# A change to a kernel

A Trainium2 kernel in raw Bass for eight cores. Each change is traced through the code before it is run; then its result is given, and at the end why.

## The inputs

From the reference program:

~~~python
kernel_name = 'mk_recurrent_d1_jaxref_1024_fc2cca'
def setup_inputs(seed: int = 0):
    np.random.seed(seed)
    _w = jnp.asarray
    def _L0_attn_setup():
        import jax, jax.numpy as jnp
        import numpy as np
        import math
        NUM_RFS = 1024
        DIM = 1024
        OUT_DIM = 1024
        B, S = (4, 2048)
        def _rfs(xw, ab, AB, gs):
            dot_products = jnp.einsum('...d,rd->...r', xw, ab[:, None] * gs)
            correction = (0.5 * jnp.sum(xw * xw, axis=-1))[..., None] * (ab * ab)
            return 1.0 / math.sqrt(NUM_RFS) * AB * jnp.exp(dot_products - correction)
        key = jax.random.key(seed)
        k1, k2, k3, k4 = jax.random.split(key, 4)
        x = jax.random.normal(k1, (B, S, DIM), dtype=jnp.float32) * 0.03
        input_weights = jax.random.normal(k2, (OUT_DIM, DIM), dtype=jnp.float32) * 0.03
        xis = jax.random.uniform(k3, (NUM_RFS,), dtype=jnp.float32) * 0.5
        proj_matrix = jax.random.normal(k4, (NUM_RFS, DIM), dtype=jnp.float32)
        return {'x': x, 'input_weights': input_weights, 'xis': xis, 'proj_matrix': proj_matrix}
    _L0_attn_in = _L0_attn_setup()
    def _L0_ffn_setup():
        import jax, jax.numpy as jnp
        import numpy as np
        D_IN, D_HID = (1024, 4096)
        def _ternary(key, shape):
            return jax.random.randint(key, shape, -1, 2).astype(jnp.float32)
        def _tlin(x, w, s):
            return jnp.einsum('bsi,oi->bso', x, w) * s
        key = jax.random.key(seed)
        ks = jax.random.split(key, 12)
        inv = lambda fan: 1.0 / np.sqrt(fan).astype(np.float32)
        return {'x': jax.random.normal(ks[0], (4, 2048, D_IN), dtype=jnp.float32), 'w1_w': _ternary(ks[1], (D_HID, D_IN)), 'w1_s': jax.random.uniform(ks[2], (D_HID,), dtype=jnp.float32) * inv(D_IN), 'w2_w': _ternary(ks[3], (D_HID, D_IN)), 'w2_s': jax.random.uniform(ks[4], (D_HID,), dtype=jnp.float32) * inv(D_IN), 'h1_w': _ternary(ks[5], (D_HID, D_HID)), 'h1_s': jax.random.uniform(ks[6], (D_HID,), dtype=jnp.float32) * inv(D_HID), 'h2_w': _ternary(ks[7], (D_HID, D_HID)), 'h2_s': jax.random.uniform(ks[8], (D_HID,), dtype=jnp.float32) * inv(D_HID), 'w3_w': _ternary(ks[9], (D_IN, D_HID)), 'w3_s': jax.random.uniform(ks[10], (D_IN,), dtype=jnp.float32) * inv(D_HID)}
    _L0_ffn_in = _L0_ffn_setup()
    _d = {
        "L0_attn_x": _L0_attn_in["x"],
        "L0_attn_input_weights": _L0_attn_in["input_weights"],
        "L0_attn_xis": _L0_attn_in["xis"],
        "L0_attn_proj_matrix": _L0_attn_in["proj_matrix"],
        "L0_ffn_w1_w": _L0_ffn_in["w1_w"],
        "L0_ffn_w1_s": _L0_ffn_in["w1_s"],
        "L0_ffn_w2_w": _L0_ffn_in["w2_w"],
        "L0_ffn_w2_s": _L0_ffn_in["w2_s"],
        "L0_ffn_h1_w": _L0_ffn_in["h1_w"],
        "L0_ffn_h1_s": _L0_ffn_in["h1_s"],
        "L0_ffn_h2_w": _L0_ffn_in["h2_w"],
        "L0_ffn_h2_s": _L0_ffn_in["h2_s"],
        "L0_ffn_w3_w": _L0_ffn_in["w3_w"],
        "L0_ffn_w3_s": _L0_ffn_in["w3_s"],
    }
    _x0 = _d["L0_attn_x"]
    _d["L0_attn_x"] = jax.random.normal(jax.random.fold_in(jax.random.key(seed), 1), (4, 4096, 1024), dtype=_x0.dtype)
    del _x0
    return _d
~~~

## The kernel

This version passes the check below. Parts that the changes do not touch are left out, as marked.

~~~python
import contextlib
from collections import deque
import numpy as np
import concourse.bass as bass
import concourse.mybir as mybir
from concourse.bass_utils import run_bass_kernel_spmd
F32 = mybir.dt.float32
BF16 = mybir.dt.bfloat16
AF = mybir.ActivationFunctionType
ALU = mybir.AluOpType
T = 2048
N = 512
TS = 2 * N
NS = T // TS
D = 1024
H = 4096
R = 1024
LN32 = float(np.log(np.sqrt(1024.0)))
EPS = 1e-5
PLAIN = (4, 0)
class Ctr:
    def __init__(self, nc, stack, name):
        self.sem = stack.enter_context(nc.semaphore(name))
        self.n = 0
    def inc(self, instr, k=1):
        instr.then_inc(self.sem, k)
        self.n += k
        return (self, self.n)
def build_nc():
# ... lines 30 to 33 left out
    v = nc.vector
    sc = nc.scalar
    xT = nc.dram_tensor("xT", [D, T], F32, kind="ExternalInput").ap()
    projT = nc.dram_tensor("projT", [D, R], F32, kind="ExternalInput").ap()
    iwT = nc.dram_tensor("iwT", [D, R], F32, kind="ExternalInput").ap()
    w12p = nc.dram_tensor("w12p", [32, 128, 2048], F32, kind="ExternalInput").ap()
    h1p = nc.dram_tensor("h1p", [16, 4, 128, 2048], F32, kind="ExternalInput").ap()
    h2p = nc.dram_tensor("h2p", [16, 4, 128, 2048], F32, kind="ExternalInput").ap()
    w3p = nc.dram_tensor("w3p", [4, 4, 128, 2048], F32, kind="ExternalInput").ap()
    colp = nc.dram_tensor("colp", [128, 144], F32, kind="ExternalInput").ap()
    y = nc.dram_tensor("y", [D, T], F32, kind="ExternalOutput").ap()
    spill = {}
    for s_ in range(NS):
        for nm in ("h1", "h2"):
            for op in ("M3", "M6"):
                spill[s_, nm, op] = nc.dram_tensor(f"spill{s_}{nm}{op}", [128, 14, N], BF16,
                                                   kind="Internal").ap()
    xn_hbm = nc.dram_tensor("xn_hbm", [128, 16 * N], BF16, kind="Internal").ap()
    s_hbm = nc.dram_tensor("s_hbm", [128, 16, N], F32, kind="Internal").ap()
    with contextlib.ExitStack() as stack:
        E = stack.enter_context
        blk = E(nc.sbuf_tensor("blk", [128, 10, 16 * N], BF16)).ap()
        wring = E(nc.sbuf_tensor("wring", [128, 8, 2048], BF16)).ap()
        tmp = E(nc.sbuf_tensor("tmp", [128, 4, N], F32)).ap()
        stg = E(nc.sbuf_tensor("stg", [128, 4, N], BF16)).ap()
        eb = E(nc.sbuf_tensor("eb", [128, 2, N], BF16)).ap()
        cols = E(nc.sbuf_tensor("cols", [128, 144], F32)).ap()
        bias_w = E(nc.sbuf_tensor("bias_w", [128, 8], F32)).ap()
        bias_f = E(nc.sbuf_tensor("bias_f", [128, 8], F32)).ap()
        ab_neg = E(nc.sbuf_tensor("ab_neg", [128, 8], F32)).ap()
        ab_sq = E(nc.sbuf_tensor("ab_sq", [128, 8], F32)).ap()
        ones_d = E(nc.sbuf_tensor("ones_d", [128, 128], BF16)).ap()
        ones_h = E(nc.sbuf_tensor("ones_h", [128, 128], BF16)).ap()
        c_eps = E(nc.sbuf_tensor("c_eps", [128, 1], F32)).ap()
        ab_col = cols[:, 0:8]
        w1s_c = cols[:, 8:40]
        w2s_c = cols[:, 40:72]
        h1s_c = cols[:, 72:104]
        h2s_c = cols[:, 104:136]
        w3s_c = cols[:, 136:144]
        def kt(b, k):
            return blk[:, b, k * N:(k + 1) * N]
        def wide(b):
            return blk[:, b, :].rearrange("p (j c) -> p j c", j=8)
        def f32b(b):
            return blk[:, b, :].bitcast(F32).rearrange("p (j c) -> p j c", j=8)
        p = [E(nc.psum_tensor(f"pb{i}", [128, N], F32)).ap() for i in range(8)]
        cT = Ctr(nc, stack, "cT")
        cV = Ctr(nc, stack, "cV")
        cS = Ctr(nc, stack, "cS")
        cG = Ctr(nc, stack, "cG")
        d_col = Ctr(nc, stack, "d_col")
        d_x = [Ctr(nc, stack, f"d_x{i}") for i in range(8)]
        d_w = [Ctr(nc, stack, f"d_w{i}") for i in range(8)]
        d_stg = [Ctr(nc, stack, f"d_stg{i}") for i in range(4)]
        d_rel = {op: Ctr(nc, stack, f"d_rel{op}") for op in ("M3", "M6")}
        d_xn = Ctr(nc, stack, "d_xn")
        d_iw = Ctr(nc, stack, "d_iw")
        d_pj = Ctr(nc, stack, "d_pj")
        d_xf = [Ctr(nc, stack, f"d_xf{i}") for i in range(16)]
        d_y = [Ctr(nc, stack, f"d_y{i}") for i in range(8)]
        d_s = Ctr(nc, stack, "d_s")
        waited = {}
        def need(eng, *toks):
            for tok in toks:
                if tok is None:
                    continue
                ctr, val = tok
                key = (id(eng), id(ctr))
                if val <= 0 or waited.get(key, 0) >= val:
                    continue
                eng.wait_ge(ctr.sem, val)
                waited[key] = val
        def V(fn, *toks):
            need(v, (cV, cV.n), *toks)
            return cV.inc(fn())
        def S(fn, *toks):
            need(sc, (cS, cS.n), *toks)
            return cS.inc(fn())
        def G(fn, *toks):
            need(g, (cG, cG.n), *toks)
            return cG.inc(fn())
        def now(ctr):
            return (ctr, ctr.n)
        banks = deque((i, None) for i in range(8))
        def take_bank():
            i, tok = banks.popleft()
            need(t, tok)
            return i
        def free_bank(i, tok):
            banks.append((i, tok))
        def mm_group(bk, pairs, onto=False, late_ops={}):
            n = len(pairs)
            ii = None
            for i, (lhs, rhs) in enumerate(pairs):
                need(t, *late_ops.get(i, ()))
                ii = t.matmul(p[bk], lhs, rhs, start=(not onto and i == 0), stop=(i == n - 1),
                              skip_group_check=onto)
            return cT.inc(ii)
        plan = []
        for s_ in range(NS):
            for i in range(32):
                plan.append(("L", (s_, "w12", i, 0), w12p[i]))
                if i % 2 == 1 and i // 2 >= PLAIN[s_]:
                    plan.append(("S", (s_, "w12", i // 2, "sum"), None))
            for nm, src, nr in (("h1", h1p, 16), ("h2", h2p, 16), ("w3", w3p, 4)):
                for r in range(nr):
                    for q in range(4):
                        plan.append(("L", (s_, nm, r, ("a21", "a22", "a11", "a12")[q]), src[r, q]))
                    for q in ("s2", "s5", "s1"):
                        plan.append(("S", (s_, nm, r, q), None))
        plan = deque(plan)
        free_slots = deque((i, ()) for i in range(8))
        slots = {}
        def pump(most=8):
            while plan and free_slots and most:
                most -= 1
                kind, key, src = plan.popleft()
                slot, toks = free_slots.popleft()
                if kind == "L":
                    need(g, *toks)
                    toks = d_w[slot].inc(g.dma_start(wring[:, slot, :], src), 16)
                slots[key] = (slot, toks)
        def give_slot(key, *toks):
            free_slots.append((slots[key][0], toks))
            pump()
        def wtile(key, k):
            return wring[:, slots[key][0], k * 128:(k + 1) * 128]
        col_tok = d_col.inc(sy.dma_start(cols, colp), 16)
        V(lambda: v.memset(ones_d, 1.0 / D))
        V(lambda: v.memset(ones_h, 0.5))
        ones_tok = V(lambda: v.memset(c_eps, EPS))
        need(t, V(lambda: v.memset(eb[:, 0, :], 0.0)))
        V(lambda: v.tensor_scalar_add(bias_w, ab_col, -LN32), col_tok)
        V(lambda: v.tensor_scalar_mul(ab_neg, ab_col, -1.0))
        sq_tok = V(lambda: v.tensor_mul(ab_sq, ab_col, ab_col))
        cols_ready = V(lambda: v.scalar_tensor_tensor(bias_f, ab_sq, -512.0, bias_w,
                                                      op0=ALU.mult, op1=ALU.add), sq_tok)
        ln = {}
        def ln_load(s_, th, b, *toks):
            need(g, *toks)
            xb = wide(b)
            c0 = s_ * TS + th * N
            for jj in range(4):
                ln[th, "x", jj] = d_x[th * 4 + jj].inc(
                    g.dma_start(xb[:, 2 * jj:2 * jj + 2, th * N:(th + 1) * N],
                                xT[jj * 256:(jj + 1) * 256, c0:c0 + N]
                                .rearrange("(j p) c -> p j c", p=128)), 16)
        def ln_square(th, b, bq, jj, *toks):
            js, cs = slice(2 * jj, 2 * jj + 2), slice(th * N, (th + 1) * N)
            ln[th, "sq", jj] = S(lambda: sc.activation(wide(bq)[:, js, cs], wide(b)[:, js, cs],
                                                       AF.Square), ln[th, "x", jj], *toks)
        def ln_stats(th, b, bq, jj):
            xb, xq = wide(b), wide(bq)
            cs = slice(th * N, (th + 1) * N)
            if jj == 0:
                need(t, ones_tok)
                ln[th, "banks"] = (take_bank(), take_bank())
            bm, bv = ln[th, "banks"]
            need(t, ln[th, "sq", jj])
            for j in (2 * jj, 2 * jj + 1):
                t.matmul(p[bm], ones_d, xb[:, j, cs], start=(j == 0), stop=(j == 7))
                ii = t.matmul(p[bv], ones_d, xq[:, j, cs], start=(j == 0), stop=(j == 7))
            if jj == 3:
                ln[th, "q"] = cT.inc(ii)
        def ln_mean(th, f0, f1, f2):
            bm, bv = ln[th, "banks"]
            ln[th, "f"] = (f0, f1, f2)
            a = V(lambda: v.tensor_copy(f0, p[bm]), ln[th, "q"])
            free_bank(bm, a)
            ln[th, "m2"] = S(lambda: sc.activation(f1, f0, AF.Square), a)
        def ln_var(th):
            bm, bv = ln[th, "banks"]
            f0, f1, f2 = ln[th, "f"]
            c = V(lambda: v.tensor_sub(f1, p[bv], f1), ln[th, "m2"])
            free_bank(bv, c)
            ln[th, "var"] = c
        def ln_rstd(th):
            f0, f1, f2 = ln[th, "f"]
            S(lambda: sc.activation(f2, f1, AF.Ln, bias=c_eps[:, 0:1]), ln[th, "var"], ones_tok)
            ln[th, "rstd"] = S(lambda: sc.activation(f2, f2, AF.Exp, scale=-0.5))
        def ln_center(th, b, ft, jj):
            f0 = ln[th, "f"][0]
            js, cs = slice(2 * jj, 2 * jj + 2), slice(th * N, (th + 1) * N)
            V(lambda: v.tensor_sub(ft(jj), wide(b)[:, js, cs],
                                   f0.unsqueeze(1).broadcast_to([128, 2, N])))
        def ln_divide(th, bx, ft, jj):
            f2 = ln[th, "f"][2]
            js, cs = slice(2 * jj, 2 * jj + 2), slice(th * N, (th + 1) * N)
            ln[th, "xn", jj] = V(lambda: v.tensor_mul(wide(bx)[:, js, cs], ft(jj),
                                                      f2.unsqueeze(1).broadcast_to([128, 2, N])),
                                 ln[th, "rstd"])
        def ln_extra(th):
            f2 = ln[th, "f"][2]
            V(lambda: v.scalar_tensor_tensor(eb[:, th, :], f2, 512.0 * EPS, f2,
                                             op0=ALU.mult, op1=ALU.mult), ln[th, "rstd"])
        def input_sum(xnb, bl, i, xs, toks):
            xn = wide(xnb)
            b11, b12 = xn[:, 0:4, 0:N], xn[:, 0:4, N:2 * N]
            b21, b22 = xn[:, 4:8, 0:N], xn[:, 4:8, N:2 * N]
            out = blk[:, bl["out11"] if i < 4 else bl["out22"],
                      i % 4 * 2048:(i % 4 + 1) * 2048].rearrange("p (k c) -> p k c", k=4)
            xs["M2"], xs["M5"] = b11, b22
            xs[("M1", "M4", "M3", "M7", "M6")[i]] = out
            fn, x, y_ = ((v.tensor_add, b11, b22), (v.tensor_sub, b21, b11), (v.tensor_sub, b12, b22),
                         (v.tensor_add, b21, b22), (v.tensor_add, b11, b12))[i]
            toks.append(V(lambda: fn(out, x, y_)))
        def w12_weight_sums(s_, r):
            (sa, ta_), (sb, tb_) = slots[s_, "w12", 2 * r, 0], slots[s_, "w12", 2 * r + 1, 0]
            so, toks = slots[s_, "w12", r, "sum"]
            a11, a12 = wring[:, sa, 0:N], wring[:, sa, N:2 * N]
            a21, a22 = wring[:, sb, 0:N], wring[:, sb, N:2 * N]
            out = lambda i: wring[:, so, i * N:(i + 1) * N]
            V(lambda: v.tensor_add(out(0), a21, a22), *toks, ta_, tb_)
            V(lambda: v.tensor_add(out(1), a11, a12))
            V(lambda: v.tensor_add(out(2), a11, a22))
            V(lambda: v.tensor_sub(a12, a12, a22))
            slots[s_, "w12", r, "sum"] = (so, V(lambda: v.tensor_sub(a21, a21, a11)))
        def w12_stage(s_, xnb, bl, xs, after_row, head, *toks):
            xn = wide(xnb)
            h = {"11": bl["M2"], "22": bl["M5"], "21": bl["M7"], "12": bl["M6"]}
            hv = {}
            gate_n = [0]
            def sums(i0, i1):
                rows = lambda b: blk[:, b, i0 * N:(i1 + 1) * N]
                for op, q in (("M2", "11"), ("M5", "22")):
                    ops_ready[op] = {0: [hv[q, i1 - 1]], i1: [hv[q, i1]]}
                for op, fn in (
                        ("M1", lambda: v.tensor_add(rows(bl["M1"]), rows(h["11"]), rows(h["22"]))),
                        ("M4", lambda: v.tensor_sub(rows(bl["M4"]), rows(h["21"]), rows(h["11"]))),
                        ("M3", lambda: v.tensor_sub(rows(bl["M3"]), rows(h["12"]), rows(h["22"]))),
                        ("M7", lambda: v.tensor_add(rows(h["21"]), rows(h["21"]), rows(h["22"]))),
                        ("M6", lambda: v.tensor_add(rows(h["12"]), rows(h["12"]), rows(h["11"])))):
                    if i0 == 0:
                        ops_ready[op] = {}
                    ops_ready[op][i0] = [V(fn)]
            def silu(half, row, src, tok):
                oc = half * 16 + row
                ts_ = gate_n[0] % 4
                gate_n[0] += 1
                return ts_, S(lambda: sc.activation(stg[:, ts_, :], src, AF.Silu,
                                                    scale=w1s_c[:, oc:oc + 1]),
                              tok, gate_free.get(ts_), now(d_stg[ts_]), col_tok)
            def product(q, row, ts_, a, b2, m2):
                oc = (int(q[0]) - 1) * 16 + row
                a = V(lambda: v.scalar_tensor_tensor(
                    kt(h[q], row), p[b2], w2s_c[:, oc:oc + 1], stg[:, ts_, :],
                    op0=ALU.mult, op1=ALU.mult), m2, a, *toks)
                gate_free[ts_] = a
                free_bank(b2, a)
                hv[q, row] = a
            def gate(i, th, b1, m1, b2, m2):
                row, half = i // 2, i % 2
                ts_, a = silu(half, row, p[b1], m1)
                free_bank(b1, a)
                product(str(half + 1) + str(th + 1), row, ts_, a, b2, m2)
            key = lambda i: (s_, "w12", i, 0)
            def chunk(i, th):
                cs = slice(th * N, (th + 1) * N)
                need(t, slots[key(i)][1])
                b1 = take_bank()
                m1 = mm_group(b1, [(wtile(key(i), k), xn[:, k, cs]) for k in range(8)])
                b2 = take_bank()
                m2 = mm_group(b2, [(wtile(key(i), 8 + k), xn[:, k, cs]) for k in range(8)])
                return i, th, b1, m1, b2, m2
            def head_chunks(n, th, jj, banks_):
                need(t, ln[th, "xn", jj])
                cs = slice(th * N, (th + 1) * N)
                ms = []
                for i in range(n):
                    need(t, slots[key(i)][1])
                    if jj == 0:
                        banks_.append((take_bank(), take_bank()))
                    for w in range(2):
                        for k in (2 * jj, 2 * jj + 1):
                            ii = t.matmul(p[banks_[i][w]], wtile(key(i), 8 * w + k), xn[:, k, cs],
                                          start=(k == 0), stop=(k == 7))
                        if jj == 3:
                            ms.append(cT.inc(ii))
                return [(i, th, banks_[i][0], ms[2 * i], banks_[i][1], ms[2 * i + 1])
                        for i in range(n)] if jj == 3 else None
            def row_plain(first, beside):
                ch = head(chunk, head_chunks, gate)
                for i in range(first):
                    c = ch[i] if i < len(ch) else chunk(i, 1)
                    gate(*c)
                    give_slot(key(i), c[5])
                    for w in beside.get(i, ()):
                        input_sum(xnb, bl, w, xs, xs_toks)
                    if i == 6:
                        w12_weight_sums(s_, PLAIN[s_])
                for i in range(first, 2 * PLAIN[s_]):
                    for th in range(2):
                        c = chunk(i, th)
                        gate(*c)
                    give_slot(key(i), c[5])
            def row(r):
                par = r % 2
                ta, tb = tmp[:, 2 * par, :], tmp[:, 2 * par + 1, :]
                ka, kb, ks = key(2 * r), key(2 * r + 1), (s_, "w12", r, "sum")
                def unit(bk, kw, k0, op, onto=False):
                    need(t, slots[kw][1])
                    return mm_group(bk, [(wtile(kw, k0 + k), xs[op][:, k, :]) for k in range(4)], onto)
                def plain(q):
                    kw = kb if q[0] == "2" else ka
                    cs = slice(0, N) if q[1] == "1" else slice(N, 2 * N)
                    bk = take_bank()
                    return bk, mm_group(bk, [(wtile(kw, 8 + k), xn[:, k, cs]) for k in range(8)])
                bb = take_bank()
                m = unit(bb, ks, 0, "M2")
                copy_tok = S(lambda: sc.copy(ta, p[bb]), m, t_free.get(2 * par))
                ba = take_bank()
                m = unit(ba, ks, 4, "M5")
                rr = V(lambda: v.tensor_add(ta, p[ba], ta), m, copy_tok)
                if r < 15:
                    w12_weight_sums(s_, r + 1)
                z21 = plain("21")
                bc = take_bank()
                m = unit(bc, ks, 8, "M1")
                give_slot(ks, m)
                vv = V(lambda: v.tensor_sub(ta, p[bc], ta), m, rr)
                free_bank(bc, vv)
                for i0, i1 in ((0, 3), (4, 7), (8, 11), (12, 13)):
                    if r == i1 + 1:
# ... lines 358 to 360 left out
                m = unit(bb, kb, 4, "M4", onto=True)
                g21 = silu(1, r, p[bb], m)
                z11 = plain("11")
                need(t, rr)
                m = unit(ba, ka, 0, "M3", onto=True)
                g12 = silu(0, r, p[ba], m)
                z22 = plain("22")
                product("21", r, *g21, *z21)
                after_row(r, 0)
                product("12", r, *g12, *z12)
                after_row(r, 1)
                need(t, g21[1])
                m = unit(bb, ka, 4, "M7", onto=True)
                give_slot(ka, m)
                a = V(lambda: v.tensor_add(tb, p[bb], ta), m, vv, t_free.get(2 * par + 1))
                free_bank(bb, a)
                g11 = silu(0, r, tb, a)
                t_free[2 * par + 1] = g11[1]
                need(t, g12[1])
                m = unit(ba, kb, 0, "M6", onto=True)
                give_slot(kb, m)
                a = V(lambda: v.tensor_add(ta, p[ba], ta), m)
                free_bank(ba, a)
                g22 = silu(1, r, ta, a)
                t_free[2 * par] = g22[1]
                product("11", r, *g11, *z11)
                product("22", r, *g22, *z22)
                after_row(r, 2)
            if head:
                xs, xs_toks = {}, []
                row_plain(8, {3: [0, 1], 4: [2, 3], 5: [4]})
            else:
                xs, xs_toks = xs
            need(t, *xs_toks)
            for r in range(PLAIN[s_], 16):
                row(r)
            sums(14, 15)
        gate_free = {}
        ops_ready = {}
        t_free = {}
        stg_n = [0]
        late = {}
        def weight_sums(s_, nm, r, which):
            a, b = {"s2": ("a21", "a22"), "s5": ("a11", "a12"), "s1": ("a11", "a22")}[which]
            ka, kb, ko = (s_, nm, r, a), (s_, nm, r, b), (s_, nm, r, which)
            so, toks = slots[ko]
            tok = V(lambda: v.tensor_add(wring[:, so, :], wring[:, slots[ka][0], :],
                                         wring[:, slots[kb][0], :]),
                    *toks, slots[ka][1], slots[kb][1])
            slots[ko] = (so, tok)
        def sub_in_place(s_, nm, r, a, b, *toks):
            sa, sb_ = slots[s_, nm, r, a][0], slots[s_, nm, r, b][0]
            tok = V(lambda: v.tensor_sub(wring[:, sa, :], wring[:, sa, :], wring[:, sb_, :]), *toks)
            slots[s_, nm, r, a] = (sa, tok)
        def row_group(s_, nm, r, bl, nxt, emit, edge):
            def edge_(u, m):
                edge(u, m)
                for fn in late.pop(u, ()):
                    fn()
# ... lines 420 to 422 left out
            def unit(bk, wq, op, onto=False):
                need(t, slots[key(wq)][1])
                return mm_group(bk, [(wtile(key(wq), k), kt(bl[op], k)) for k in range(16)],
                                onto, ops_ready.get(op, {}))
# ... lines 427 to 467 left out
            m = unit(ba, "a21", "M6", onto=True)
            give_slot(key("a21"), m)
            a = V(lambda: v.tensor_add(ta, p[ba], ta), m)
            free_bank(ba, a)
            t_free[2 * par] = emit("22", r, ta, a)
            if nxt:
                weight_sums(*nxt, "s1")
            edge_(6, m)
        def hidden_stage(s_, nm, bl, s_col, nxt_nm, first_tok):
# ... lines 477 to 483 left out
            def sums_out(r):
                i = 2 * (r % 2)
                a = V(lambda: v.tensor_sub(stg[:, i + 1, :], stg[:, i, :], kt(o22, r)),
                      o_tok["12", r], o_tok["22", r], now(d_stg[i + 1]))
                need(sy, a)
                d_stg[i + 1].inc(sy.dma_start(spill[s_, nm, "M3"][:, r, :], stg[:, i + 1, :]), 16)
                a = V(lambda: v.tensor_add(stg[:, i, :], stg[:, i, :], kt(o11, r)), o_tok["11", r])
                need(sy, a)
                d_stg[i].inc(sy.dma_start(spill[s_, nm, "M6"][:, r, :], stg[:, i, :]), 16)
            def sums_here(r, src):
                if r == 15:
                    fetch("M6", 2)
                    fetch("M6", 3)
                a = V(lambda: v.tensor_sub(kt(nb["M3"], r), src, kt(o22, r)),
                      o_tok["12", r], o_tok["22", r], end["u1"])
                c = V(lambda: v.tensor_add(kt(nb["M6"], r), src, kt(o11, r)), o_tok["11", r])
                gate_free[2 * (r % 2)] = c
                if r == 15:
                    ops_ready["M3"] = {0: [reload_tok["M3"]], 14: [a]}
                    ops_ready["M6"] = {0: [reload_tok["M6"]], 14: [c]}
            def emit(q, r, src, tok):
                oc = (16 if q[0] == "2" else 0) + r
                if q != "12":
                    dst = kt(bl["out" + q], r)
                    a = S(lambda: sc.activation(dst, src, AF.Gelu, scale=s_col[:, oc:oc + 1]),
                          tok, *first_tok)
                else:
                    i = 2 * (r % 2)
                    a = S(lambda: sc.activation(stg[:, i, :], src, AF.Gelu,
                                                scale=s_col[:, oc:oc + 1]),
                          tok, now(d_stg[i]), gate_free.get(i))
                o_tok[q, r] = a
                if q == "22":
                    if r < 14:
                        late[0] = [lambda: sums_out(r)]
                    else:
                        late[15 - r] = [lambda: sums_here(r, stg[:, 2 * (r % 2), :])]
                return a
            def most(b):
                return blk[:, b, 0:15 * N]
            def whole(b):
                return blk[:, b, :]
            def fetch(op, i, m=None):
                need(sy, m, *([now(d) for d in d_stg] if i == 0 else []))
                ks = slice((0, 4, 8, 11)[i], (4, 8, 11, 14)[i])
                reload_tok[op] = d_rel[op].inc(
                    sy.dma_start(blk[:, nb[op], ks.start * N:ks.stop * N].rearrange("p (k c) -> p k c", c=N),
                                 spill[s_, nm, op][:, ks, :]), 16)
            def edge_last(u, m):
                end[f"u{u}"] = m
                if 1 <= u <= 4:
                    fetch("M3", u - 1, m)
                elif u >= 5:
                    fetch("M6", u - 5, m)
                if u == 2:
                    end["s1"] = V(lambda: v.tensor_add(most(nb["M1"]), most(o11), most(o22)),
                                  m, o_tok["22", 14], o_tok["11", 14])
                elif u == 3:
                    end["s4"] = V(lambda: v.tensor_sub(most(nb["M4"]), most(o21), most(o11)),
                                  m, o_tok["21", 14])
                elif u == 6:
                    ops_ready["M2"] = {0: [o_tok["11", 14]], 15: [o_tok["11", 15]]}
                    ops_ready["M5"] = {0: [o_tok["22", 14]], 15: [o_tok["22", 15]]}
                    a = V(lambda: v.tensor_add(kt(nb["M1"], 15), kt(o11, 15), kt(o22, 15)),
                          o_tok["11", 15], o_tok["22", 15])
                    ops_ready["M1"] = {0: [end["s1"]], 15: [a]}
                    a = V(lambda: v.tensor_sub(kt(nb["M4"], 15), kt(o21, 15), kt(o11, 15)),
                          o_tok["21", 15])
                    ops_ready["M4"] = {0: [end["s4"]], 15: [a]}
                    ops_ready["M7"] = {0: [V(lambda: v.tensor_add(whole(o21), whole(o21), whole(o22)))]}
            for r in range(16):
                nxt = (s_, nm, r + 1) if r < 15 else (s_, nxt_nm, 0)
                row_group(s_, nm, r, bl, nxt, emit, edge_last if r == 15 else (lambda u, m: None))
            nb["end"] = end
            return nb
        b_x, b_q, b_xn = 7, 8, 9
        S(lambda: sc.activation(tmp[:, 0, 0:1], c_eps, AF.Ln), ones_tok)
        ln_load(0, 0, b_x)
        pump(3)
        ln_load(0, 1, b_x)
        pump()
        bl = {"M2": 0, "M5": 1, "M1": 2, "M4": 3, "M7": 4, "M3": 5, "M6": 6,
              "out11": 7, "out22": 8, "out21": 9}
        ft = [lambda jj, b=b: f32b(b)[:, 2 * jj:2 * jj + 2, :] for b in (5, 6)]
        lnf = [f32b(4)[:, i, :] for i in range(6)]
        for _ in range(24):
            t.matmul(p[7], ones_d, eb[:, 0, :], start=True, stop=True)
        for jj in range(4):
            ln_square(0, b_x, b_q, jj)
            ln_stats(0, b_x, b_q, jj)
        ln_mean(0, *lnf[0:3])
        ln_center(0, b_x, ft[0], 0)
        ln_var(0)
        ln_rstd(0)
        for jj in range(4):
            ln_square(1, b_x, b_q, jj)
        ln_center(0, b_x, ft[0], 1)
        ln_divide(0, b_xn, ft[0], 0)
        ln_divide(0, b_xn, ft[0], 1)
        def head0(chunk, head_chunks, gate):
            bk = []
            head_chunks(3, 0, 0, bk)
            ln_center(0, b_x, ft[0], 2)
            ln_divide(0, b_xn, ft[0], 2)
            head_chunks(3, 0, 1, bk)
            ln_stats(1, b_x, b_q, 0)
            ln_center(0, b_x, ft[0], 3)
            ln_divide(0, b_xn, ft[0], 3)
            head_chunks(3, 0, 2, bk)
            ln_stats(1, b_x, b_q, 1)
            ch = head_chunks(3, 0, 3, bk)
            S(lambda: sc.activation(tmp[:, 0, 0:1], c_eps, AF.Silu), ones_tok)
            ln_stats(1, b_x, b_q, 2)
            ln_stats(1, b_x, b_q, 3)
            gate(*ch[0])
            gate(*ch[1])
            ln_mean(1, *lnf[3:6])
            gate(*ch[2])
            ln_var(1)
            ln_rstd(1)
            for i in range(3, 8):
                c = chunk(i, 0)
                if i < 7:
                    ln_center(1, b_x, ft[1], i - 3)
                    ln_divide(1, b_xn, ft[1], i - 3)
                gate(*c)
            bk = []
            for jj in range(4):
                ch = head_chunks(3, 1, jj, bk)
            ln_extra(0)
            ln_extra(1)
            need(sy, ln[1, "xn", 3])
            xn_out.append(d_xn.inc(sy.dma_start(xn_hbm, blk[:, b_xn, :]), 16))
            return ch
        xn_out = []
        xn_b = b_xn
        xs_next = None
        first_toks = [[], xn_out]
        for s_ in range(NS):
            last = s_ == NS - 1
            def after_row(r, i):
                if r == 15:
                    weight_sums(s_, "h1", 0, ("s2", "s5", "s1")[i])
            w12_stage(s_, xn_b, bl, xs_next, after_row, None if s_ else head0, *first_toks[0])
            bl = hidden_stage(s_, "h1", bl, h1s_c, "h2", first_toks[1])
            end = bl.pop("end")
            bl = hidden_stage(s_, "h2", bl, h2s_c, "w3", [end["u4"], end["u5"], end["u6"]])
            end = bl.pop("end")
            fr1, fr2, fr3 = bl["out11"], bl["out22"], bl["out21"]
            w3_end = {}
            if not last:
                g_tok = {}
                fetched = {}
                def fetch_edge(u, m):
                    if u < 4:
                        j = 2 * u
                        need(g, end["u6"])
                        fetched["pj"] = d_pj.inc(
                            g.dma_start(wide(fr2)[:, j:j + 2, :], projT[j * 128:(j + 2) * 128, :]
                                        .rearrange("(j p) r -> p j r", p=128)), 16)
                    elif u == 4:
                        need(sy, end["u5"], *xn_out)
                        fetched["xn"] = d_xn.inc(sy.dma_start(blk[:, fr3, :], xn_hbm), 16)
                def emit(q, r, src, tok):
                    oc = (4 if q[0] == "2" else 0) + r
                    th = int(q[1]) - 1
                    dst = wide(fr1)[:, oc, th * N:(th + 1) * N]
                    a = S(lambda: sc.activation(dst, src, AF.Silu, scale=w3s_c[:, oc:oc + 1]),
                          tok, end["u5"])
                    g_tok[oc, th] = a
                    return a
                def edge(u, m):
                    w3_end[u] = m
                    if u == 0:
                        need(g, m)
                        w3_end["iw"] = d_iw.inc(
                            g.dma_start(wide(bl["M2"]), iwT.rearrange("(j p) r -> p j r", p=128)), 16)
                    elif u == 1:
                        ln_load(1, 0, bl["M5"], m)
                        ln_load(1, 1, bl["M5"])
                for r in range(4):
                    row_group(s_, "w3", r, bl, (s_, "w3", r + 1) if r < 3 else None, emit,
                              {1: fetch_edge, 3: edge}.get(r, lambda u, m: None))
                pj_tok, xn_tok = fetched["pj"], fetched["xn"]
                b_iw, b_x, b_sq, b_q, b_wt, b_f, b_xn1 = (
                    bl["M2"], bl["M5"], bl["M1"], bl["M4"], bl["M7"], bl["M3"], bl["M6"])
                pj = wide(fr2)
                iw, sq = wide(b_iw), wide(b_sq)
                wt = wide(b_wt)
                fv = wide(b_f)
                rot = [0]
                tf = {}
                f_tok = {}
                def expo(dst, bk, m, row, col, bias, scale, *toks):
                    i = rot[0] % 4
                    rot[0] += 1
                    a = V(lambda: v.scalar_tensor_tensor(tmp[:, i, :], row, col, p[bk],
                                                         op0=ALU.mult, op1=ALU.add),
                          m, tf.get(i), t_free.get(i))
                    free_bank(bk, a)
                    a = S(lambda: sc.activation(dst, tmp[:, i, :], AF.Exp, bias=bias, scale=scale),
                          a, cols_ready, *toks)
                    tf[i] = a
                    return a
                def feats(th, xb, *toks):
                    xn = wide(xb)
                    cs = slice(th * N, (th + 1) * N)
                    need(t, pj_tok, *toks)
                    for rc in range(8):
                        bk = take_bank()
                        m = mm_group(bk, [(pj[:, j, rc * 128:(rc + 1) * 128], xn[:, j, cs])
                                          for j in range(8)])
                        f_tok[th] = expo(fv[:, rc, cs], bk, m, eb[:, th, :], ab_col[:, rc:rc + 1],
                                         bias_f[:, rc:rc + 1], ab_col[:, rc:rc + 1], w3_end[5])
                    return m
# ... lines 699 to 710 left out
                def x_load(n_, s__, *toks):
                    oc, th = y_at[n_]
                    need(sy, *toks)
                    c0 = s__ * TS + th * N
                    x_tok[n_] = d_xf[n_].inc(
                        sy.dma_start(xf[n_], xT[oc * 128:(oc + 1) * 128, c0:c0 + N]), 16)
# ... lines 717 to 740 left out
                def wt_tile(rc, oh):
                    bk = take_bank()
                    m = mm_group(bk, [(pj[:, j, rc * 128:(rc + 1) * 128],
                                       iw[:, j, oh * N:(oh + 1) * N]) for j in range(8)])
                    return m, expo(wt[:, rc, oh * N:(oh + 1) * N], bk, m, qb[:, oh, :],
                                   ab_neg[:, rc:rc + 1], bias_w[:, rc:rc + 1],
                                   ab_col[:, rc:rc + 1], w3_end[6])
# ... lines 748 to 814 left out
            else:
# ... lines 816 to 818 left out
                def where(q, r):
                    oc = (4 if q[0] == "2" else 0) + r
                    th = int(q[1]) - 1
                    return (slice(oc * 128, (oc + 1) * 128),
                            slice(s_ * TS + th * N, s_ * TS + (th + 1) * N), oc, th)
                def load(n0, x_after, s_after):
                    need(sy, *x_after, *s_after)
                    for n_ in range(n0, n0 + 4):
                        rows, cs, oc, th = where(*order[n_])
                        d_xf[n_ % 8].inc(sy.dma_start(xf[:, n_ % 8, :], xT[rows, cs]), 16)
                        in_tok[n_] = d_xf[n_ % 8].inc(
                            sy.dma_start(sv[n_], s_hbm[:, 2 * oc + th, :]), 16)
# ... lines 831 to 833 left out
                def finish():
                    n_, gi, a = owed.pop(0)
                    q, r = order[n_]
                    rows, cs, oc, th = where(q, r)
                    i = n_ % 8
                    st = sv[n_]
                    a = V(lambda: v.tensor_mul(st, st, stg[:, gi, :]), a, in_tok[n_])
                    gate_free[gi] = a
                    a = V(lambda: v.tensor_add(xf[:, i, :], xf[:, i, :], st))
                    need(sy, a)
                    tok = d_y[i].inc(sy.dma_start(y[rows, cs], xf[:, i, :]), 16)
                    y_tok[n_] = tok
                y_tok = {}
                def emit(q, r, src, tok):
                    rows, cs, oc, th = where(q, r)
                    n_ = done[0]
                    done[0] += 1
                    gi = n_ % 4
                    a = S(lambda: sc.activation(stg[:, gi, :], src, AF.Silu,
                                                scale=w3s_c[:, oc:oc + 1]),
                          tok, gate_free.get(gi), now(d_stg[gi]))
                    owed.append((n_, gi, a))
                    return a
                def edge_load(r):
                    def edge(u, m):
                        if r > 0 and u < 4 or r == 3 and u > 3:
                            finish()
                        if r == 3 and u == 5:
                            finish()
                        if r == 0 and u == 3:
                            load(0, [end["u5"]], [now(d_s)])
                        elif r == 1 and u == 0:
                            load(4, [], [end["u6"]])
                        elif r in (1, 2) and u == 6:
                            load(4 * r + 4, [y_tok[n_] for n_ in range(4 * r - 4, 4 * r)], [])
# ... lines 869 to 875 left out
def _cols(w):
    return w.reshape(-1, 128).T
def _pack_first(w1, w2):
    def tiles(w):
        return w.reshape(2, 16, 128, 8, 128).transpose(1, 0, 4, 3, 2).reshape(32, 128, 1024)
    return np.ascontiguousarray(np.concatenate([tiles(w1), tiles(w2)], axis=2))
def _pack_quads(w):
    O, I = w.shape
    a = w.reshape(2, O // 256, 128, 2, 16, 128).transpose(0, 3, 1, 5, 4, 2)
    a = a.reshape(2, 2, O // 256, 128, 2048)
    return np.ascontiguousarray(np.stack([a[1, 0], a[1, 1], a[0, 0], a[0, 1]], axis=1))
_NC_CACHE = {}
# ... lines 888 to 909 left out
        xc = np.ascontiguousarray(x[c * T:(c + 1) * T])
# ... lines 911 to 920 left out
~~~

## The check

Each version is built for the chip and then run in the instruction-level simulator with its race detector on. The run must end, and the outputs must be finite and agree with the reference within bounds. A version can fail by a data race, a semaphore race, a deadlock, NaN or inf, wrong values, a read of memory that it has not written, or a refusal by the build. The simulator fills memory that was never written with NaN and refuses most reads of bytes that still belong to an earlier tile.

## Change 1, to the kernel above

~~~diff
--- before.py
+++ after.py
@@ -65,6 +65,7 @@
         ones_d = E(nc.sbuf_tensor("ones_d", [128, 128], BF16)).ap()
         ones_h = E(nc.sbuf_tensor("ones_h", [128, 128], BF16)).ap()
         c_eps = E(nc.sbuf_tensor("c_eps", [128, 1], F32)).ap()
+        table_sc = E(nc.sbuf_tensor("table_sc", [128, 1], F32)).ap()
         ab_col = cols[:, 0:8]
         w1s_c = cols[:, 8:40]
         w2s_c = cols[:, 40:72]
@@ -215,8 +216,11 @@
         def ln_center(th, b, ft, jj):
             f0 = ln[th, "f"][0]
             js, cs = slice(2 * jj, 2 * jj + 2), slice(th * N, (th + 1) * N)
-            V(lambda: v.tensor_sub(ft(jj), wide(b)[:, js, cs],
-                                   f0.unsqueeze(1).broadcast_to([128, 2, N])))
+            ln[th, "center", jj] = V(lambda: v.tensor_sub(
+                ft(jj), wide(b)[:, js, cs], f0.unsqueeze(1).broadcast_to([128, 2, N])))
+        def ln_centered(th, bc, ft, jj):
+            js, cs = slice(2 * jj, 2 * jj + 2), slice(th * N, (th + 1) * N)
+            ln[th, "xc", jj] = S(lambda: sc.copy(wide(bc)[:, js, cs], ft(jj)), ln[th, "center", jj])
         def ln_divide(th, bx, ft, jj):
             f2 = ln[th, "f"][2]
             js, cs = slice(2 * jj, 2 * jj + 2), slice(th * N, (th + 1) * N)
@@ -274,13 +278,14 @@
                 return ts_, S(lambda: sc.activation(stg[:, ts_, :], src, AF.Silu,
                                                     scale=w1s_c[:, oc:oc + 1]),
                               tok, gate_free.get(ts_), now(d_stg[ts_]), col_tok)
-            def product(q, row, ts_, a, b2, m2):
+            def product(q, row, ts_, a, b2, m2, src=None):
                 oc = (int(q[0]) - 1) * 16 + row
                 a = V(lambda: v.scalar_tensor_tensor(
-                    kt(h[q], row), p[b2], w2s_c[:, oc:oc + 1], stg[:, ts_, :],
-                    op0=ALU.mult, op1=ALU.mult), m2, a, *toks)
+                    kt(h[q], row), p[b2] if src is None else src, w2s_c[:, oc:oc + 1],
+                    stg[:, ts_, :], op0=ALU.mult, op1=ALU.mult), m2, a, *toks)
                 gate_free[ts_] = a
-                free_bank(b2, a)
+                if src is None:
+                    free_bank(b2, a)
                 hv[q, row] = a
             def gate(i, th, b1, m1, b2, m2):
                 row, half = i // 2, i % 2
@@ -296,6 +301,27 @@
                 b2 = take_bank()
                 m2 = mm_group(b2, [(wtile(key(i), 8 + k), xn[:, k, cs]) for k in range(8)])
                 return i, th, b1, m1, b2, m2
+            def head_centered(i, jj, banks_):
+                need(t, ln[0, "xc", jj], slots[key(i)][1])
+                if jj == 0:
+                    banks_[i] = (take_bank(), take_bank())
+                for w in range(2):
+                    for k in (2 * jj, 2 * jj + 1):
+                        ii = t.matmul(p[banks_[i][w]], wtile(key(i), 8 * w + k), wide(b_xc)[:, k, 0:N],
+                                      start=(k == 0), stop=(k == 7))
+                return cT.inc(ii)
+            def head_scale(i, banks_, m):
+                f2, k0 = ln[0, "f"][2], i % 2 * 2
+                for w in range(2):
+                    a = V(lambda: v.tensor_mul(tmp[:, k0 + w, :], p[banks_[i][w]], f2),
+                          m, ln[0, "rstd"], t_free.get(k0 + w))
+                    free_bank(banks_[i][w], a)
+                return a
+            def head_gate(i, a):
+                row, half, k0 = i // 2, i % 2, i % 2 * 2
+                ts_, a = silu(half, row, tmp[:, k0, :], a)
+                t_free[k0] = a
+                product(str(half + 1) + "1", row, ts_, a, None, a, tmp[:, k0 + 1, :])
             def head_chunks(n, th, jj, banks_):
                 need(t, ln[th, "xn", jj])
                 cs = slice(th * N, (th + 1) * N)
@@ -313,7 +339,7 @@
                 return [(i, th, banks_[i][0], ms[2 * i], banks_[i][1], ms[2 * i + 1])
                         for i in range(n)] if jj == 3 else None
             def row_plain(first, beside):
-                ch = head(chunk, head_chunks, gate)
+                ch = head(chunk, head_chunks, gate, (head_centered, head_scale, head_gate))
                 for i in range(first):
                     c = ch[i] if i < len(ch) else chunk(i, 1)
                     gate(*c)
@@ -556,8 +582,8 @@
                 row_group(s_, nm, r, bl, nxt, emit, edge_last if r == 15 else (lambda u, m: None))
             nb["end"] = end
             return nb
-        b_x, b_q, b_xn = 7, 8, 9
-        S(lambda: sc.activation(tmp[:, 0, 0:1], c_eps, AF.Ln), ones_tok)
+        b_x, b_q, b_xn, b_xc = 7, 8, 9, 2
+        S(lambda: sc.activation(table_sc, c_eps, AF.Ln), ones_tok)
         ln_load(0, 0, b_x)
         pump(3)
         ln_load(0, 1, b_x)
@@ -573,32 +599,34 @@
             ln_stats(0, b_x, b_q, jj)
         ln_mean(0, *lnf[0:3])
         ln_center(0, b_x, ft[0], 0)
+        ln_centered(0, b_xc, ft[0], 0)
         ln_var(0)
         ln_rstd(0)
+        for jj in range(1, 4):
+            ln_center(0, b_x, ft[0], jj)
+            ln_centered(0, b_xc, ft[0], jj)
         for jj in range(4):
             ln_square(1, b_x, b_q, jj)
-        ln_center(0, b_x, ft[0], 1)
-        ln_divide(0, b_xn, ft[0], 0)
-        ln_divide(0, b_xn, ft[0], 1)
-        def head0(chunk, head_chunks, gate):
-            bk = []
-            head_chunks(3, 0, 0, bk)
-            ln_center(0, b_x, ft[0], 2)
+        def head0(chunk, head_chunks, gate, centered):
+            head_centered, head_scale, head_gate = centered
+            bk, m = {}, {}
+            for i, jj in ((0, 0), (0, 1), (1, 0), (1, 1), (0, 2), (0, 3), (1, 2), (1, 3)):
+                m[i] = head_centered(i, jj, bk)
+            ln_divide(0, b_xn, ft[0], 0)
+            ln_divide(0, b_xn, ft[0], 1)
+            a0 = head_scale(0, bk, m[0])
             ln_divide(0, b_xn, ft[0], 2)
-            head_chunks(3, 0, 1, bk)
-            ln_stats(1, b_x, b_q, 0)
-            ln_center(0, b_x, ft[0], 3)
+            a1 = head_scale(1, bk, m[1])
             ln_divide(0, b_xn, ft[0], 3)
-            head_chunks(3, 0, 2, bk)
-            ln_stats(1, b_x, b_q, 1)
-            ch = head_chunks(3, 0, 3, bk)
-            S(lambda: sc.activation(tmp[:, 0, 0:1], c_eps, AF.Silu), ones_tok)
-            ln_stats(1, b_x, b_q, 2)
-            ln_stats(1, b_x, b_q, 3)
-            gate(*ch[0])
-            gate(*ch[1])
+            for jj in range(4):
+                m[2] = head_centered(2, jj, bk)
+            S(lambda: sc.activation(table_sc, c_eps, AF.Silu), ones_tok)
+            for jj in range(4):
+                ln_stats(1, b_x, b_q, jj)
+            head_gate(0, a0)
+            head_gate(1, a1)
             ln_mean(1, *lnf[3:6])
-            gate(*ch[2])
+            head_gate(2, head_scale(2, bk, m[2]))
             ln_var(1)
             ln_rstd(1)
             for i in range(3, 8):
~~~

### Trace

1. The diff, hunk by hunk.
- Allocation: `table_sc`, [128,1] F32.
- `ln_center` now records `ln[th,"center",jj]`. The new `ln_centered` copies `ft(jj)` by ScalarE into `wide(bc)`, block 2, th columns.
- `product` gains `src`; with it, no PSUM operand and no `free_bank`.
- New `head_centered` (PE, block 2, `cT`), `head_scale` (VectorE, PSUM to `tmp`, frees banks) and `head_gate` (silu and product out of `tmp`, sets `t_free`).
- `row_plain` passes the three functions to `head`.
- Main body: `b_xc` = 2, the dummy Ln goes to `table_sc`, and all four th-0 centers and copies come before `head0`.
- `head0`: chunks 0 to 2 of th 0 run from centered data. The `head_chunks(3, 0, jj, bk)` calls are gone. The divides stay.

2. Space. Bytes per partition: blk 163840, wring 32768, tmp 8192, stg 4096, eb 2048, cols 576, four 32-byte tiles 128, ones 512, c_eps 4, which is 212164. `table_sc` makes 212168. The Trainium skill puts usable space at about 208 KiB, so about 600 bytes remain. It fits.

3. Block 2 contents. Is it free while it holds xc? `bl["M1"]` is 2, first written by `sums` on VectorE after row 4. By then VectorE has waited on `cT` tokens of later matmuls, and `cT` follows PE order, so the head_centered reads are done. The first writer is `ln_centered`, gated by `ln[th,"center",jj]`. The reader waits on `ln[0,"xc",jj]` for each jj. Columns 0:N are both written and read. Nothing is wrong here.

4. Block 5 (`ft[0]`). It is written by the centers, then read by the ScalarE copies and the VectorE divides. The next write is `sums` to M3, long after VectorE has waited on later `cS` tokens from silu. Block 4 (`lnf`): head_gate(1) writes `kt(4,0)`, bytes 0 to 1023, inside f0 of th 0. All th-0 centers are earlier on VectorE, each `V` waiting on `(cV, cV.n)`. f2 sits at bytes 4096 to 6143, and rows 0 to 3 of "21" end at 4095. So f2 survives to `ln_extra(0)`.

5. `tmp`. i=0 uses tmp 0 and 1, i=1 uses 2 and 3, i=2 uses 0 and 1 again. head_scale(2) waits on `t_free.get(0)`, the silu token of head_gate(0). tmp 1 is read only by VectorE's product, ordered by `cV`. Row 4 writes tmp 0 on ScalarE: the silu of head_gate(2) had already waited for the last VectorE write there. Operands: `tensor_mul` has one PSUM input, and product reads SBUF only; both are legal.

6. Values. PSUM holds W times the centered x, columns are tokens, and f2 is the rstd replicated over partitions, so the product equals the old result up to rounding. Per bank, start comes at k=0 and stop at k=7; the order (0,0),(0,1),(1,0),(1,1),(0,2),(0,3),(1,2),(1,3) keeps k ascending for each i in its own banks.

7. Banks, by hand. The deque starts 0..7. ln_stats(0) takes 0 and 1, and they come back: 2,3,4,5,6,7,0,1. head_centered takes 2,3 for i=0 and 4,5 for i=1. head_scale(0) appends 2,3 and head_scale(1) appends 4,5. head_centered(2) takes 6,7; ln_stats(1) takes 0,1. The deque is then 2,3,4,5. ln_mean(1) appends 0, head_scale(2) appends 6,7, ln_var(1) appends 1. chunk(3,0) therefore gets banks 2 and 3. No shortage arises.

8. Deadlock. PE waits on xc, slots and squares. ScalarE's copies wait on centers. VectorE's head_scale waits on `cT` and rstd. Slots 0 to 7 hold L0 to L7 before `head`. No wait points back, so there is no cycle.

9. Waits removed with `head_chunks(3, 0, jj, bk)`. Its first line is `need(t, ln[th, "xn", jj])`, so formerly PE waited for all four th-0 divides. `head_centered` waits on `ln[0, "xc", jj]` instead. Does something else make PE wait for `ln[0,"xn",jj]` before chunk(3,0)? `chunk` has `need(t, slots[key(i)][1])`, a `d_w` token, and `take_bank`. It then reads `xn[:, k, cs]` for k 0..7 in block 9.

10. VectorE order in head0: divide 0, divide 1, head_scale(0) w=0, w=1, divide 2, head_scale(1) w=0, w=1, divide 3, product 0, and so on. chunk(3,0) takes bank 2 with the token of head_scale(0) w=0. That covers divides 0 and 1 (k 0..3) only. Divide 2 writes k 4,5 and divide 3 writes k 6,7, both with larger `cV` values. The second group takes bank 3, token w=1 of head_scale(0), still before divide 2.

11. Could an indirect wait cover them? PE's other waits in head0 before chunk(3,0) are: xc tokens on `cS`, earlier than the head's divides; `ln[1,"sq",jj]`, ScalarE squares issued before head0 and independent of the divides; banks 0 and 1 in ln_stats(1), whose tokens are ln_mean(0) and ln_var(0); and `d_w` loads. None follows divide 2 or 3. chunk(4,0) gets banks 4 and 5, tokens of head_scale(1), which cover divide 2 but not divide 3. chunk(5,0) takes bank 0 from ln_mean(1), after all divides; by then the reads have been made.

12. Timing may hide it: PE has 16 head matmuls for i=2 and 16 stats matmuls in between. That gives no ordering. The Trainium skill's overview says the engines run independently and synchronize only through semaphores, so VectorE's writes of block 9 and PE's reads remain unordered.

13. Weighing. The accumulations, tmp reuse, space and banks hold. The one fault is the lost wait on the th-0 normalised input: divides 2 and 3 write `wide(9)` columns 0:N while chunk(3,0) (and chunk(4,0) for divide 3) may read them. The order is missing on every schedule, so the race detector should report it; reading unwritten bytes would need an unlucky schedule and ranks below. Hidden parts of row and row_group come later and do not alter this. The forecast is a data race on the SBUF block of xn.

Verdict before the run: it fails with a data race (chance of passing: 5 in 100).

### Result

The version failed with a data race.

~~~text
RaceCondition: Single-core race (core 0)
READ(blk) without proper synchronization with prior op WRITE(blk) which is DVE instruction #19, but this READ is only synchronized with DVE instructions through #17.
Prior Instruction I-230 : DVE TensorTensor out=[dt.bfloat16@blk_set+77824:[[81920, 128], [1024, 2], [1, 512]]] in=[dt.float32@blk_set+22528:[[40960, 128], [1, 1024]], dt.float32@blk_set+17408:[[40960, 128], [0, 2], [1, 512]]] op=AluOpType.mult  update:S[cV]++1
Current Instruction I-321 :  PE Matmult out=[dt.float32@pb2_set:[[512, 128], [1, 512]]] in=[dt.bfloat16@blk_set+77824:[[81920, 128], [1, 512]], dt.bfloat16@wring_set+6656:[[16384, 128], [1, 128]]] start_tensor_calc=False stop_tensor_calc=False tile_size=(128, 128) tile_position=(0, 0) 
~~~

## Trying a fix

Steps 9 and 10 found it: the write, DVE #19, is divide 2, and I-321 is `chunk(3, 0)` at k=4 into `pb2`, ordered only through #17, `head_scale(0)` w=0. One PE wait on divide 3's `cV` token covers chunks 3 to 7.

~~~diff
--- before.py
+++ after.py
@@ -630,4 +630,5 @@
             ln_var(1)
             ln_rstd(1)
+            need(t, ln[0, "xn", 3])
             for i in range(3, 8):
                 c = chunk(i, 0)
~~~

Each VectorE instruction waits for the previous `cV` count, so the token of divide 3 covers all four th-0 divides before `chunk(3, 0)` reads block 9. Divide 3 depends only on head_centered matmuls already issued on PE, so no cycle arises. No space or bank is added. A second fault in the reused `tmp` tiles or block 2 remains possible, but the printed waits order those uses, so a pass is likely. Chance of passing: 94 in 100.

The patched version passed the check.

The run confirms that one PE wait for divide 3 restores the order for the later chunks; the patched version was not run on a chip. It cures the fault, but the k-tiles of divides 0 to 2 in `chunk(3, 0)` now wait for divide 3 too, which they do not need. "Divide 3 depends only on head_centered matmuls" is false: `ln_divide` also waits on `ln[0, "rstd"]`, from ScalarE. No cycle follows, since that needs no later PE work.

## Why change 1 failed

The rule comes from the Trainium skill's architecture overview: engines run in parallel and only semaphores order them, so a reader on another engine must be ordered, by its own wait or through earlier ones, after the last write of what it reads. Before the change, `need(t, ln[th, "xn", jj])` in the th-0 `head_chunks` calls gave PE that wait ahead of every later chunk. A chip could read stale or half-written `xn`, so harm is possible there (not run).

The trace in hindsight. Steps 9, 10 and 11 decided the case and hold: the removed wait, the bank token that ends ahead of divide 2, and the absence of an indirect wait. Step 3's "after row 4" is loose: the printed pair (0, 3) and test `r == i1 + 1` likely put the first `sums` inside `row(4)`, though the call itself is left out; its conclusion is unaffected. The second exposure, `chunk(4, 0)` against divide 3, needs no wait of its own in the patched version, because the new wait precedes it on PE. The patched version keeps the space, `tmp`, block 2 and bank arrangements unchanged, so its pass supports those closures in the simulator.

To carry over. When a change moves early consumers onto a different buffer, list the semaphore waits their removed calls carried, and check that each remaining reader of the old buffer is still ordered, directly or through other waits, after the last write of the bytes it reads, since a recycled bank's token may cover only part of it.
